# A change to a kernel

A Trainium2 kernel in raw Bass for eight cores. Each change is traced through the code before it is run; then its result is given, and at the end why.

## The inputs

The reference program's inputs, by name, type and shape, before any split over the cores:

~~~text
x: float32 [128, 32, 512]
itok_B_0_15: int32 [128]
itok_B_0_2: int32 [128]
L0_cond_weights: float32 [16, 32, 32]
L0_attn_w_qkv: float32 [6144, 512]
L0_attn_w_dense: float32 [512, 4096]
L0_cond2_W: float32 [512, 512]
L0_cond2_lora_A: float32 [5, 512, 32]
L0_cond2_lora_B_w: float32 [512, 32]
L0_ffn_qweight: int32 [512, 512]
L0_ffn_scale: float32 []
L0_ffn_zero_point: float32 []
L0_ffn_bias: float32 [512]
~~~

## The kernel

This version passes the check below. Parts that the changes do not touch are left out, as marked.

~~~python
from contextlib import ExitStack
import numpy as np
import concourse.bass as bass
from concourse import mybir
from concourse.alu_op_type import AluOpType as ALU
CORES = 8
P = 128
def build_program(nc, shapes):
    f32, f16, i32 = mybir.dt.float32, mybir.dt.float16, mybir.dt.int32
    ACT = mybir.ActivationFunctionType
    AX = mybir.AxisListType
    B, S, E, NCOND, NLAB, R, KV, G = shapes
    D = P
    TB = P // S
    TOK = B * S
    NT = TOK // P
    NC = E // P
    WT = G + 2 + NC
    VT, KT, QT, DT = 0, 1, 2, 2 + G
    PAIRS = WT // 2
    QKV_PAIRS = DT // 2
    GROUP = 6
    PROJ = G + 2
# ... lines 24 to 27 left out
    HL = ((0, 0), (0, 1), (1, 0))
# ... lines 29 to 31 left out
    x_cols = ext("x_cols", [P, NC, TOK])
    w_pairs = ext("w_pairs", [QKV_PAIRS, P, 2, E])
    w_qkv = ext("w_qkv", [KV - 1, P, DT, E])
# ... lines 35 to 42 left out
    out = nc.dram_tensor("out", [NC, P, TOK], f32, kind="ExternalOutput").ap()
# ... lines 44 to 46 left out
    with ctx:
# ... lines 48 to 51 left out
        tokens_memory = sb("tokens_memory", [P, DT, E])
        split_memory = sb("split_memory", [P, NC, E])
        WQ = [sb("WQ0", [P, DT, E]), sb("WQ1", [P, DT, E]), tokens_memory]
        WD = [sb("WD0", [P, NC, E]), sb("WD1", [P, NC, E]), split_memory]
        WS = [sb(f"WS{m}", [P, WT, 2, NC, P], f16) for m in range(2)]
        X2 = sb("X2", [P, NC, TOK])
        XN = tokens_memory[:, 0:NT, :]
        XB = XN.rearrange("p n e -> p (n e)").rearrange("p (c t) -> p c t", c=NC)
        CHL = sb("CHL", [P, 2, NC, TOK], f16)
        QHL = sb("QHL", [P, 2, B, G, S], f16)
        KHL = sb("KHL", [P, 2, B, S], f16)
        VHL = [sb(f"VHL{m}", [P, 2, NT, D], f16) for m in range(2)]
        PHL = sb("PHL", [P, 2, NT, G, S], f16)
        AHL = sb("AHL", [P, 2, G, TOK], f16)
        XHL = split_memory[:, :, :].rearrange("p c e -> p (c e)").bitcast(f16).rearrange("p (h c t) -> p h c t", h=2, c=NC)
# ... lines 67 to 76 left out
        FB = sb("FB", [P, NC, E])
        FQ = sb("FQ", [P, NC, E])
        fall = FQ[:, 0, :]
        M = sb("M", [P, NC, E])
        MHL = sb("MHL", [P, 2, NC, E], f16)
        LA = sb("LA", [P, NC, NLAB * R])
        LAHL = sb("LAHL", [P, 2, NC, NLAB * R], f16)
        LBN = PR[:, :, :].rearrange("p b s -> p (b s)").rearrange("p (c j) -> p c j", c=NC)
        LB = sb("LB", [P, E])
        BST = sb("BST", [P, E], f16)
        LOWM = sb("LOWM", [P, NT, NLAB, R])
        LOWF = sb("LOWF", [P, NT, R])
        LOWS = sb("LOWS", [P, NT, NJ, R], f16)
        LOWT = sb("LOWT", [P, TOK], f16)
        onehot = sb("onehot", [P, NT, NLAB])
        bias = sb("bias", [P, NC])
        fsc = cond[:, 2 * NT + 1:2 * NT + 3].bitcast(f32)
        mask = sb("mask", [P, S])
        ident = sb("ident", [P, P])
        ident16 = sb("ident16", [P, P], f16)
        xmaxs = sb("xmaxs", [P, 2])
        bounds = sb("bounds", [P, 8])
        gmax = [sb(f"gmax{m}", [P, GROUP]) for m in range(2)]
        gall = [sb(f"gall{m}", [P, P * GROUP]) for m in range(2)]
        wsc = [sb(f"wsc{j}", [P, 13]) for j in range(KV + 1)]
        wts = [sb(f"wts{j}", [P, 3]) for j in range(KV + 1)]
        fsum = sb("fsum", [P, 22])
        turn_in = [sb(f"turn_in{m}", [P, P]) for m in range(4)]
        turn_max = [sb(f"turn_max{m}", [P, 1]) for m in range(4)]
        turn_diag = [sb(f"turn_diag{m}", [P, 8]) for m in range(4)]
        ones = sb("ones", [P, P])
        xsc = sb("xsc", [P, 12])
        pP = [pb(f"pP{m}") for m in range(2)]
        pA = [pb(f"pA{m}") for m in range(2)]
        pD = [pb(f"pD{m}") for m in range(2)]
        pS = pb("pS")
        pT = pb("pT")
        pT16 = pT[:, :].bitcast(f16)
        pC = [*pP, pT, pS]
        pM = [*pA, *pD]
        pE = [pS, *pA, pT]
        pY = [*pP, *pA]
        pL = [pS, pD[1]]
        pTurn = [pT, pS, pS, pT]
        names = """wcond_in idx_in la_in lb_in bias_in xt_in out_done
            rows_ready pool_turn ident16_ready bd_clear bd_ready chain clear_done ones_ready
            xmax_ready cscale_ready c_done c_hi c_lo
            turn_ready turn_t turn_diag_ready turn_all turn_read
            group_max group_out group_in wscale_ready w1scale_ready d1scale_ready w0_hi w0_lo wq_hi wd_hi wq_scaled wd_scaled wq_lo wd_lo
            p_done p_hi p_lo s_done s_read s_sub exp_done p_full pr_hi pr_lo
            s_turned p_norm a_done a_hi a_lo d_done x2_done
            ffn_ready m_done m_copied f_part f_out f_in f_scaled m_hi m_lo onehot_ready
            x2_max x2_scaled x_hi x_lo xb_ready low_done low_sel low_full low_hi low_lo low_t lowt_copied
            y_done ot_ready""".split()
        s = {n: ctx.enter_context(nc.semaphore(n)) for n in names}
        gath_in = [ctx.enter_context(nc.semaphore(f"gath_in{n}")) for n in range(NT)]
        x_in = [ctx.enter_context(nc.semaphore(f"x_in{n}")) for n in range(2)]
        quant_in = [ctx.enter_context(nc.semaphore(f"quant_in{c}")) for c in range(NC)]
        base_in = [ctx.enter_context(nc.semaphore(f"base_in{c}")) for c in range(NC)]
        w_first = [ctx.enter_context(nc.semaphore(f"w_first{k}")) for k in range(QKV_PAIRS)]
        wq_in = [ctx.enter_context(nc.semaphore(f"wq_in{m}")) for m in range(3)]
        wd_in = [ctx.enter_context(nc.semaphore(f"wd_in{m}")) for m in range(3)]
        IDENT_TURN = 2
        out_parts = [(c, slice(0, TOK)) for c in range(NC - 1)] + [
            (NC - 1, slice(0, TOK // 2)), (NC - 1, slice(TOK // 2, TOK))]
        def pair32(i, k):
            if k < QKV_PAIRS:
                return WQ[i % 3][:, 2 * k:2 * k + 2, :]
            return WD[i % 3][:, 2 * k - DT:2 * k - DT + 2, :]
        def pair16(i, k, h):
            return WS[i % 2][:, 2 * k:2 * k + 2, h, :, :].rearrange("p r c d -> p r (c d)")
        def pair_scale(i, k):
            if k < QKV_PAIRS:
                return wts[i][:, min(k, 1):min(k, 1) + 1]
            return wts[i + 1][:, 2:3]
        def high_of_pair(i, k):
            if k >= QKV_PAIRS:
                return s["wd_hi"], i * (PAIRS - QKV_PAIRS) + k - QKV_PAIRS + 1
            return (s["w0_hi"], k + 1) if i == 0 else (s["wq_hi"], (i - 1) * QKV_PAIRS + k + 1)
        def scaled_pair(i, k):
            if k >= QKV_PAIRS:
                return s["wd_scaled"], i * (PAIRS - QKV_PAIRS) + k - QKV_PAIRS + 1
            return s["wq_scaled"], (i - 1) * QKV_PAIRS + k + 1
        def low_of_pair(i, k):
            if k >= QKV_PAIRS:
                return s["wd_lo"], i * (PAIRS - QKV_PAIRS) + k - QKV_PAIRS + 1
            return (s["w0_lo"], k + 1) if i == 0 else (s["wq_lo"], (i - 1) * QKV_PAIRS + k + 1)
        def group_parts(j):
            return sum((QKV_PAIRS if 1 < n < KV else 0) + (PAIRS - QKV_PAIRS if n != 2 else 0) for n in range(1, j + 1))
        def attention(i):
            return AHL if i < KV - 1 else QHL[:, :, :, :, :].rearrange("p h b g s -> p h (b g s)").rearrange(
                "p h (g t) -> p h g t", g=G)
        def pDense(i, c):
            return pP[3 - c] if i == KV - 2 and c >= 2 else pD[c % 2]
        turned_bank = pS[:, :].rearrange("p (b t) -> p b t", b=B)
        def chunked(ap):
            return ap.rearrange("p (c d) -> p c d", c=NC)
        block = ctx.enter_context(nc.Block())
        @block.sync
        def _(sp):
            def load_qkv(i):
                if i == 2:
                    sp.wait_ge(s["xmax_ready"], 2)
                    sp.wait_ge(s["c_done"], NT)
                if i >= 3:
                    sp.wait_ge(*low_of_pair(i - 3, QKV_PAIRS - 1))
                sp.dma_start(WQ[i % 3][:, :, :], w_qkv[i - 1]).then_inc(wq_in[i % 3], 16)
            def load_dense(i):
                if i >= 3:
                    sp.wait_ge(*low_of_pair(i - 3, PAIRS - 1))
                sp.dma_start(WD[i % 3][:, :, :], w_dense[i]).then_inc(wd_in[i % 3], 16)
            def load_fold(c):
                sp.dma_start(FQ[:, c, :].bitcast(i32), q_ffn[c]).then_inc(quant_in[c], 16)
                sp.dma_start(FB[:, c, :], w_base[c]).then_inc(base_in[c], 16)
            def load_first(k):
                sp.dma_start(pair32(0, k), w_pairs[k]).then_inc(w_first[k], 16)
            def group_rows_out(j):
                sp.wait_ge(s["group_max"], group_parts(j))
                sp.dma_start(group_rows[j], gmax[j % 2][:, :]).then_inc(s["group_out"], 16)
            def group_rows_in(j):
                sp.wait_ge(s["group_out"], 16 * j)
                if j >= 3:
                    sp.wait_ge(s["wscale_ready"], j)
                sp.dma_start(gall[j % 2][:, :], group_rows[j].rearrange("p c -> (p c)").unsqueeze(0).to_broadcast(
                    [P, P * GROUP])).then_inc(s["group_in"], 16)
            def spread_fold():
                sp.wait_ge(s["f_part"], 4)
                sp.dma_start(fold_rows_max, fsum[:, 0:4]).then_inc(s["f_out"], 16)
                sp.wait_ge(s["f_out"], 16)
                sp.dma_start(fall, fold_rows_max.rearrange("p c -> (p c)").unsqueeze(0).to_broadcast(
                    [P, P * 4])).then_inc(s["f_in"], 16)
            load_fold(0)
            load_fold(1)
            half = NT // 2
            for n in range(2):
                sp.dma_start(XN[:, n * half:(n + 1) * half, :], x_rows[n]).then_inc(x_in[n], 16)
            load_first(0)
            sp.wait_ge(s["pool_turn"], 1)
            load_fold(2)
            load_first(1)
            load_first(2)
            load_fold(3)
            load_qkv(1)
            load_dense(0)
            sp.dma_start(LBN[:, :, :], lora_b).then_inc(s["lb_in"], 16)
            load_dense(1)
            load_qkv(2)
            sp.dma_start(X2[:, :, :], x_cols).then_inc(s["xt_in"], 16)
            group_rows_out(1)
            group_rows_in(1)
            load_qkv(3)
            group_rows_out(2)
            group_rows_in(2)
            load_dense(2)
            sp.dma_start(LA[:, :, :], lora_a).then_inc(s["la_in"], 16)
            sp.dma_start(bias[:, :], ffn_bias).then_inc(s["bias_in"], 16)
            for i in range(1, KV):
                if i + 3 < KV:
                    load_qkv(i + 3)
                if i + 2 < KV:
                    load_dense(i + 2)
                if i + 2 <= KV:
                    group_rows_out(i + 2)
                    group_rows_in(i + 2)
                if i == 4:
                    spread_fold()
            for n, (c, tokens) in enumerate(out_parts):
                sp.wait_ge(s["ot_ready"], n + 1)
                sp.dma_start(out[c, :, tokens], XB[:, c, tokens]).then_inc(s["out_done"], 16)
            sp.wait_ge(s["out_done"], 16 * len(out_parts))
        @block.gpsimd
        def _(pool):
            turns = [0]
            def turn(ins):
                turns[0] += 1
# ... lines 252 to 283 left out
            for c in range(NC):
                pool.wait_ge(s["x2_done"], KV * NC - NC + c + 1)
                pool.tensor_scalar(XB[:, c, :], X2[:, c, :], bias[:, c:c + 1], None, ALU.add).then_inc(s["xb_ready"], 1)
        @block.scalar
        def _(act):
# ... lines 289 to 315 left out
            def attended(i, j):
                act.wait_ge(s["a_done"], i + 1)
                act.activation(attention(i)[:, 0, :, j * P:(j + 1) * P],
                               pE[j][:, :].rearrange("p (g t) -> p g t", g=G), ACT.Copy).then_inc(s["a_hi"], 1)
# ... lines 320 to 333 left out
            def folded_high(h):
                part = slice(h * NC // 2, (h + 1) * NC // 2)
                act.wait_ge(s["f_scaled"], 3)
                act.activation(MHL[:, 0, part, :], M[:, part, :], ACT.Copy, scale=fsum[:, 13:14]).then_inc(s["m_hi"], 1)
                if h == 0:
                    act.activation(LAHL[:, 0, :, :], LA[:, :, :], ACT.Copy, scale=fsum[:, 14:15]).then_inc(s["m_hi"], 1)
                else:
                    act.activation(BST[:, :], LB[:, :], ACT.Copy, scale=fsum[:, 15:16]).then_inc(s["m_hi"], 1)
# ... lines 342 to 344 left out
            for h in range(2):
                tiles = slice(h * NT // 2, (h + 1) * NT // 2)
                for n in range(NT)[tiles]:
                    act.wait_ge(gath_in[n], 16)
                for a in range(TB):
                    q = slice(a * S, (a + 1) * S)
# ... lines 351 to 374 left out
            for i in range(1, KV):
# ... lines 376 to 399 left out
                if i == 1:
                    for j in range(TB):
# ... lines 402 to 425 left out
            end = KV - 1
            for j in range(TB):
                attended(end, j)
            act.wait_ge(s["x2_scaled"], 1)
            for c in range(NC):
                act.wait_ge(s["x2_done"], end * NC + c + 1)
                act.activation(XHL[:, 0, c, :], X2[:, c, :], ACT.Copy, scale=xsc[:, 8:9]).then_inc(s["x_hi"], 1)
# ... lines 433 to 436 left out
            act.activation(LOWT[:, :], pT16[:, 0:TOK], ACT.Copy).then_inc(s["lowt_copied"], 1)
        @block.vector
        def _(dve):
# ... lines 440 to 445 left out
            def powers(src, power, inverse):
                yield dve.tensor_scalar(power, src, 1e-30, 2.0, ALU.max, ALU.mult)
                yield dve.tensor_scalar(power.bitcast(i32), power.bitcast(i32), 0x7F800000, None, ALU.bitwise_and)
                yield dve.tensor_scalar(inverse.bitcast(i32), power.bitcast(i32), -1.0, float(254 << 23),
                                        ALU.mult, ALU.add)
# ... lines 451 to 460 left out
            dve.tensor_scalar(rows[:, :], cond[:, 0:NT], float(S), cond[:, NT:NT + 1], ALU.mult, ALU.add).then_inc(s["rows_ready"], 1)
# ... lines 462 to 478 left out
            def group_max(i, k):
                j = i if k < QKV_PAIRS else i + 1
                column = 0 if k == 0 else k + 1
                if j >= 3 and k == (0 if j < KV else QKV_PAIRS):
                    dve.wait_ge(s["group_out"], 16 * (j - 2))
                pair_max(i, k, gmax[j % 2][:, column:column + 1]).then_inc(s["group_max"], 1)
# ... lines 485 to 500 left out
            def part_scales(j, a, b, ready):
# ... lines 502 to 505 left out
                dve.tensor_scalar(wts[j][:, a:b].bitcast(i32), sc[:, 3 + a:3 + b].bitcast(i32), -1.0, float((254 + 15) << 23),
                                  ALU.mult, ALU.add).then_inc(s[ready], 1)
# ... lines 508 to 542 left out
            def attended(i, j):
                dve.wait_ge(s["a_hi"], i * TB + j + 1)
                low(attention(i)[:, 1, :, j * P:(j + 1) * P], pE[j][:, :].rearrange("p (g t) -> p g t", g=G),
                    attention(i)[:, 0, :, j * P:(j + 1) * P], "a_lo", 1.0)
            def update(i, c):
                if i == 0 and c == 0:
                    dve.wait_ge(s["xt_in"], 16)
                dve.wait_ge(s["d_done"], i * NC + c + 1)
                dve.scalar_tensor_tensor(X2[:, c, :], pDense(i, c)[:, :], wsc[i + 1][:, 12:13], X2[:, c, :],
                                         ALU.mult, ALU.add).then_inc(s["x2_done"], 1)
            def spread(row):
                return row[:, :].unsqueeze(2).to_broadcast([P, B, S])
            def scores(i):
# ... lines 556 to 558 left out
                dve.tensor_tensor(S1[:, :, :], turned_bank,
                                  mask[:, :].unsqueeze(1).to_broadcast([P, B, S]), ALU.add).then_inc(s["s_read"], 1)
# ... lines 561 to 565 left out
            def probabilities(i):
                dve.wait_ge(s["exp_done"], i + 1)
                chained([dve.tensor_reduce(ssum[:, :], turned_bank, AX.X, ALU.add)])
# ... lines 569 to 584 left out
            chained([dve.tensor_scalar(bounds[:, 5:6].bitcast(i32), bounds[:, 4:5].bitcast(i32), -1.0,
                                       float(254 << 23), ALU.mult, ALU.add)])
            dve.tensor_scalar(bounds[:, 6:7], bounds[:, 5:6], SPLIT, None, ALU.mult).then_inc(s["cscale_ready"], 1)
            dve.tensor_scalar(wsc[0][:, 3:4], bounds[:, 2:3], 1.0, None, ALU.mult).then_inc(s["turn_read"], 1)
            chained([dve.tensor_scalar(wsc[0][:, 6:7].bitcast(i32), bounds[:, 2:3].bitcast(i32), -1.0,
                                       float(254 << 23), ALU.mult, ALU.add)])
            dve.tensor_scalar(wts[0][:, 0:1], wsc[0][:, 6:7], SPLIT, None, ALU.mult).then_inc(s["wscale_ready"], 1)
            dve.wait_ge(s["cscale_ready"], 1)
            def mixed_low(n):
                tile = slice(n * P, (n + 1) * P)
# ... lines 595 to 629 left out
                for l in range(NLAB):
                    dve.tensor_scalar(onehot[:, :, l], label[:, :], float(l), EVAC, ALU.is_equal, ALU.mult
                                      ).then_inc(s["onehot_ready"], 1)
            def folded_max(n, src):
                absmax(fsum[:, n:n + 1], src).then_inc(s["f_part"], 1)
            def folded_scales():
                largest, power, inverse = fsum[:, 4:7], fsum[:, 7:10], fsum[:, 10:13]
                both, common, undo = fsum[:, 16:17], fsum[:, 17:18], fsum[:, 18:19]
                dve.wait_ge(s["f_in"], 16)
                chained([dve.tensor_reduce(fsum[:, 19:21], fall.rearrange("q (p c) -> q c p", p=P)[:, 0:2, :],
                                           AX.X, ALU.max)])
                chained([dve.tensor_reduce(fsum[:, 5:7], fall.rearrange("q (p c) -> q c p", p=P)[:, 2:4, :],
                                           AX.X, ALU.max)])
                chained([dve.tensor_reduce(fsum[:, 4:5], fsum[:, 19:21], AX.X, ALU.max)])
                chained(powers(largest, power, inverse))
                chained([dve.tensor_scalar(both, power[:, 1:2], power[:, 2:3], 1.0 / (EVAC * SPLIT), ALU.mult, ALU.mult)])
                chained([dve.tensor_tensor(common, power[:, 0:1], both, ALU.max)])
                chained([dve.tensor_scalar(undo.bitcast(i32), common.bitcast(i32), -1.0, float(254 << 23), ALU.mult, ALU.add)])
                dve.tensor_scalar(fsum[:, 13:14], undo, SPLIT, None, ALU.mult).then_inc(s["f_scaled"], 1)
                dve.tensor_scalar(fsum[:, 14:15], inverse[:, 1:2], SPLIT, None, ALU.mult).then_inc(s["f_scaled"], 1)
                dve.tensor_scalar(fsum[:, 15:16], undo, power[:, 1:2], 1.0 / EVAC, ALU.mult, ALU.mult).then_inc(s["f_scaled"], 1)
            def folded_low(dst, src, high, scale):
                dve.scalar_tensor_tensor(dst, src, scale, high, ALU.mult, ALU.subtract).then_inc(s["m_lo"], 1)
            def folded_part(i):
                halves = [slice(0, NC // 2), slice(NC // 2, NC)]
                if i == 3:
                    dve.wait_ge(s["m_copied"], NC)
                    folded_max(0, flat(M[:, halves[0], :]))
                    dve.wait_ge(s["m_copied"], NC + 1)
                    folded_max(3, LB[:, :])
                if i == 4:
                    folded_max(1, flat(M[:, halves[1], :]))
                    dve.wait_ge(s["la_in"], 16)
                    folded_max(2, flat(LA[:, :, :]))
            def next_max(pairs):
                for pair in pairs:
                    if pair is not None:
                        group_max(*pair)
            def folded_lows(h):
                part = slice(h * NC // 2, (h + 1) * NC // 2)
                dve.wait_ge(s["m_hi"], 2 * h + 2)
                folded_low(MHL[:, 1, part, :], M[:, part, :], MHL[:, 0, part, :], fsum[:, 13:14])
                if h == 0:
                    folded_low(LAHL[:, 1, :, :], LA[:, :, :], LAHL[:, 0, :, :], fsum[:, 14:15])
                else:
                    low_rows = slice(P // 2, P)
                    folded_low(BST[low_rows, :], LB[low_rows, :], BST[low_rows, :], fsum[low_rows, 15:16])
            def first_step():
                for k in range(QKV_PAIRS):
                    if k == 2:
                        projected(0, QT)
                    pair_max(1, k, turn_in[2][:, k:k + 1]).then_inc(s["turn_ready"], 1)
                projected(0, QT + 1)
                spread_max(2, 3)
                scores_scales(0)
                group_max(0, QKV_PAIRS)
                second_scales()
                projected(0, QT + 2)
                group_max(0, QKV_PAIRS + 1)
                projected(0, QT + 3)
                group_max(2, 0)
                group_max(2, 1)
                scores(0)
                group_max(2, 2)
                projected(1, VT)
                projected(1, KT)
                probabilities(0)
                probabilities_low(0)
            def value_max():
                dve.wait_ge(s["p_done"], (KV - 1) * PROJ + VT + 1)
                absmax(turn_in[3][:, NC:NC + 1], pP[VT % 2][:, :]).then_inc(s["x2_max"], 1)
            def residual_max(c):
                dve.wait_ge(s["x2_done"], (KV - 2) * NC + c + 1)
                absmax(turn_in[3][:, c:c + 1], X2[:, c, :]).then_inc(s["x2_max"], 1)
            first_step()
            for i in range(1, KV):
                more = i + 1 < KV
                if i == KV - 1:
                    dve.wait_ge(s["p_hi"], i * PROJ + VT + 1)
                    value_max()
# ... lines 710 to 716 stand in the diff
                    ahead = [None, None, None, *ahead]
                folded_part(i)
                if i == 3:
                    one_hot()
                if i == KV - 2:
                    folded_scales()
# ... lines 723 to 734 stand in the diff
                    attended(i - 1, 1)
                if i == KV - 1:
                    attended(i - 1, 2)
                    attended(i - 1, 3)
                next_max(ahead[0:1] if i > 1 else [])
                projected(i, QT + 1)
                if i == 1:
                    for k in range(QKV_PAIRS, PAIRS):
                        pair_max(1, k, turn_in[1][:, k - QKV_PAIRS:k - QKV_PAIRS + 1]).then_inc(s["turn_ready"], 1)
                    attended(i - 1, 0)
                    attended(i - 1, 1)
                if i == KV - 1:
                    folded_lows(0)
                if more:
                    attended(i - 1, 2)
                if i > 1:
                    next_max(ahead[1:2])
                projected(i, QT + 2)
                if more:
                    attended(i - 1, 3)
                next_max(ahead[2:3] if i > 1 else [])
                if i == KV - 1:
                    folded_lows(1)
                projected(i, QT + 3)
                if i == 1:
                    next_max(ahead[0:1])
                    update(0, 0)
                    weight_scales(2, 2)
                elif i == 2:
                    weight_scales(3)
                else:
                    next_max(ahead[3:4])
                if more:
                    if i > 1:
                        update(i - 1, 0)
                    scores(i)
                    update(i - 1, 1)
                    if i == 1:
                        spread_max(1, 2, 0, 3)
                    next_max(ahead[1:2] if i == 1 else ahead[4:5] if i > 2 else ahead[3:5])
                    probabilities(i)
                    update(i - 1, 2)
                    probabilities_low(i)
# ... lines 778 to 784 stand in the diff
            probabilities(end)
            update(end - 1, 1)
            probabilities_low(end)
            residual_max(0)
            update(end - 1, 2)
            residual_max(1)
            for j in range(TB):
                attended(end, j)
            update(end - 1, NC - 1)
            for c in range(2, NC):
                residual_max(c)
# ... lines 796 to 801 stand in the diff
            dve.wait_ge(s["turn_read"], 8)
            chained([dve.tensor_scalar(xsc[:, 4:5], xsc[:, 3:4], wsc[KV][:, 12:13], EVAC * SPLIT * G * D,
                                       ALU.mult, ALU.mult)])
            chained([dve.tensor_tensor(xsc[:, 5:6], xsc[:, 4:5], xsc[:, 2:3], ALU.add)])
            chained(powers(xsc[:, 5:6], xsc[:, 6:7], xsc[:, 7:8]))
            dve.tensor_scalar(xsc[:, 8:9], xsc[:, 7:8], SPLIT, None, ALU.mult).then_inc(s["x2_scaled"], 1)
            dve.tensor_scalar(xsc[:, 9:10], xsc[:, 6:7], fsum[:, 17:18], SPLIT ** -2, ALU.mult, ALU.mult
# ... lines 809 to 815 stand in the diff
            dve.wait_ge(s["x_hi"], NC)
            dve.scalar_tensor_tensor(XHL[:, 1, NC - 1, :], X2[:, NC - 1, :], xsc[:, 8:9], XHL[:, 0, NC - 1, :],
                                     ALU.mult, ALU.subtract).then_inc(s["x_lo"], 1)
            dve.wait_ge(s["onehot_ready"], NLAB)
            for m in range(2):
                dve.wait_ge(s["low_done"], m + 1)
                tiles = slice(m * half, (m + 1) * half)
                dve.tensor_tensor(LOWM[:, tiles, :, :],
                                  pL[m][:, 0:half * NLAB * R].rearrange("p (n l r) -> p n l r", n=half, l=NLAB),
                                  onehot[:, tiles, :].unsqueeze(3).to_broadcast([P, half, NLAB, R]),
                                  ALU.mult).then_inc(s["low_sel"], 1)
            dve.wait_ge(s["low_sel"], 2)
            dve.tensor_reduce(LOWF[:, :, :], LOWM[:, :, :, :].rearrange("p n l r -> p n r l"), AX.X, ALU.add
                              ).then_inc(s["low_full"], 1)
# ... lines 830 to 838 stand in the diff
        def _(pe):
            mm = nc.tensor.matmul
            def fold(mc, between=None):
                pe.wait_ge(base_in[mc], 16)
                pe.wait_ge(s["ffn_ready"], mc + 1)
                for ic in range(NC):
                    last = mm(pM[ic][:, :], FB[:, mc, ic * P:(ic + 1) * P], FQ[:, mc, :],
                              start=(mc == 0), stop=(mc == NC - 1))
                    if mc == NC - 1:
                        last.then_inc(s["m_done"], 1)
                    if ic == 0 and between:
                        between()
            def turn(m):
                mm(pTurn[m][:, 0:P], turn_in[m][:, :], ident[:, :], start=True, stop=True).then_inc(s["turn_t"], 1)
            def spread(m, count, n=None):
                pe.wait_ge(s["turn_diag_ready"], n or m + 1)
                mm(pTurn[m][:, P:P + count], ones[:, :], turn_diag[m][:, 0:count], start=True, stop=True
                   ).then_inc(s["turn_all"], 1)
            def mix(n):
                pe.wait_ge(s["bd_ready"], TB * (n // (NT // 2) + 1))
                pe.wait_ge(x_in[n // (NT // 2)], 16)
                if n == 2:
                    pe.wait_ge(s["turn_read"], 1)
                for c in range(NC):
                    last = mm(pC[n][:, c * P:(c + 1) * P], XN[:, n, c * P:(c + 1) * P], bd[:, n, :], start=True, stop=True)
                last.then_inc(s["c_done"], 1)
            fold(0)
            fold(1)
            mix(0)
            mix(1)
            pe.wait_ge(s["pool_turn"], IDENT_TURN)
            pe.wait_ge(s["ones_ready"], 1)
            pe.wait_ge(s["turn_ready"], 3)
            turn(0)
            fold(2, lambda: spread(0, 3))
            mix(2)
            mix(3)
            def weights_split(i, k):
                pe.wait_ge(*high_of_pair(i, k))
                pe.wait_ge(*low_of_pair(i, k))
            def bank_free(i, t):
                if i * PROJ + t >= 2:
                    pe.wait_ge(s["p_lo"], i * PROJ + t - 1)
            def values(i):
                weights_split(i, VT // 2)
                bank_free(i, VT)
                for n in range(NT):
                    if i == 0:
                        pe.wait_ge(s["c_lo"], n + 1)
                    for c in range(NC):
                        for h, w in HL:
                            last = mm(pP[VT % 2][:, n * D:(n + 1) * D], CHL[:, h, c, n * P:(n + 1) * P],
                                      WS[i % 2][:, VT, w, c, :],
                                      start=(c == 0 and h + w == 0), stop=(c == NC - 1 and h == 1))
                last.then_inc(s["p_done"], 1)
            def project(i, t, between=None, chunk=NC // 2):
                weights_split(i, t // 2)
                bank_free(i, t)
                if i == 0:
                    pe.wait_ge(s["c_lo"], NT)
                for c in range(NC):
                    for w, h in HL:
                        last = mm(pP[t % 2][:, :], WS[i % 2][:, t, w, c, :], CHL[:, h, c, :],
                                  start=(c == 0 and w + h == 0), stop=(c == NC - 1 and w == 1))
                    if c == chunk and between:
                        between()
                last.then_inc(s["p_done"], 1)
            def scores(i):
                pe.wait_ge(s["p_lo"], (i + 1) * PROJ)
                if i > 0:
                    pe.wait_ge(s["a_lo"], (i - 1) * TB + 1)
                for n in range(NT):
                    for q, k in HL:
                        for j in range(TB):
                            b = n * TB + j
                            last = mm(pS[j * S:(j + 1) * S, n * P:(n + 1) * P], KHL[:, k, b, :],
                                      QHL[:, q, b, :, :].rearrange("p g t -> p (g t)"),
                                      start=(q + k == 0), stop=(q == 1))
                last.then_inc(s["s_done"], 1)
            def attend(i):
                if i == 0:
                    pe.wait_ge(s["m_copied"], NC + 1)
                if i == 1:
                    pe.wait_ge(s["turn_read"], 6)
                pe.wait_ge(s["pr_lo"], i + 1)
                for n in range(NT):
                    for v, p in HL:
                        for j in range(TB):
                            rows = slice(j * S, (j + 1) * S)
                            last = mm(pE[j][:, :].rearrange("p (g n s) -> p n g s", g=G, n=NT)[:, n, :, :],
                                      VHL[i % 2][rows, v, n, :], PHL[rows, p, n, :, :],
# ... lines 930 to 942 stand in the diff
                            for w in range(2):
# ... lines 944 to 953 stand in the diff
                for mc in range(NC):
                    last = mm(pT[:, :], LBN[:, mc, :], FQ[:, mc, :], start=(mc == 0), stop=(mc == NC - 1))
                last.then_inc(s["m_done"], 1)
            def turn_first():
                pe.wait_ge(s["turn_ready"], 5)
                turn(1)
            values(0)
            project(0, KT, turn_first)
            spread(1, 2)
            fold(3)
            def turn_second():
                pe.wait_ge(s["turn_read"], 3)
                pe.wait_ge(s["turn_ready"], 8)
                turn(2)
            project(0, QT)
            project(0, QT + 1)
            project(0, QT + 2, turn_second, 0)
            project(0, QT + 3, lambda: spread(2, 3), 0)
            fold_rows()
            pe.wait_ge(s["turn_read"], 5)
            scores(0)
            for i in range(1, KV):
                values(i)
                project(i, KT)
                if i > 1:
                    attend(i - 1)
                project(i, QT)
                project(i, QT + 1)
                if i == 1:
                    attend(i - 1)
                project(i, QT + 2)
                project(i, QT + 3)
                if i < KV - 1:
                    dense(i - 1, 0)
                    scores(i)
                    for c in range(1, NC):
                        if i == 1 and c == 2:
                            pe.wait_ge(s["a_lo"], TB)
                            pe.wait_ge(s["turn_ready"], 10)
                            mm(pTurn[0][:, 0:P], turn_in[1][:, :], ident[:, :], start=True, stop=True).then_inc(s["turn_t"], 1)
                        dense(i - 1, c)
                    if i == 1:
                        pe.wait_ge(s["turn_diag_ready"], 4)
                        mm(pTurn[0][:, P:P + 2], ones[:, :], turn_diag[1][:, 0:2], start=True, stop=True
                           ).then_inc(s["turn_all"], 1)
            end = KV - 1
            dense(end - 1, 0, [0])
            scores(end)
            dense(end - 1, 0, [1])
            dense(end - 1, 1)
            dense(end - 1, 2)
            dense(end - 1, 3, [0])
# ... lines 1006 to 1027 stand in the diff
                for ic in range(NC):
                    for h, w in HL:
                        last = mm(pL[n // 2][:, at:at + NLAB * R], XHL[:, h, ic, n * P:(n + 1) * P], LAHL[:, w, ic, :],
                                  start=(ic == 0 and h + w == 0), stop=(ic == NC - 1 and h == 1))
# ... lines 1032 to 1052 stand in the diff
    from concourse.bass_utils import run_bass_kernel_spmd
    x, w_qkv, w_dense = np.asarray(x), np.asarray(L0_attn_w_qkv), np.asarray(L0_attn_w_dense)
    B, S, E = x.shape
    lora_a = np.asarray(L0_cond2_lora_A)
    NLAB, _, R = lora_a.shape
    KV, G = 8, 4
    NC, BC = E // P, B // CORES
    NT, TB = BC * S // P, P // S
    def chunk_rows(a):
        return np.ascontiguousarray(a.reshape(NC, P, -1).transpose(1, 0, 2))
    def chunks(a):
        return np.ascontiguousarray(a.reshape(NC, P, -1))
    by_head = w_qkv.reshape(KV * (G + 2), P, E)
    q, k, v = by_head[:KV * G].reshape(KV, G, P, E), by_head[KV * G:KV * G + KV], by_head[KV * G + KV:]
    tiles = np.concatenate([v[:, None], k[:, None], q], axis=1)
    tiles = tiles.reshape(KV, G + 2, P, NC, P).transpose(0, 4, 1, 3, 2).reshape(KV, P, G + 2, E)
    dense = w_dense.reshape(NC, P, KV, G, P).transpose(2, 4, 0, 3, 1).reshape(KV, P, NC, E)
    def per_token(idx):
        return np.ascontiguousarray(np.repeat(idx.reshape(NT, TB), S, axis=1).T)
    def turned(a):
        return np.ascontiguousarray(a.reshape(NT, TB, -1).transpose(1, 0, 2).reshape(a.shape))
    shared = {
        "w_pairs": np.ascontiguousarray(tiles[0].reshape(P, (G + 2) // 2, 2, E).transpose(1, 0, 2, 3)),
        "w_qkv": np.ascontiguousarray(tiles[1:]),
        "w_dense": np.ascontiguousarray(dense),
        "w_cond": np.ascontiguousarray(np.asarray(L0_cond_weights)),
        "w_base": chunks(np.asarray(L0_cond2_W)),
        "q_ffn": chunks(np.asarray(L0_ffn_qweight).T),
        "lora_a": chunk_rows(lora_a.transpose(1, 0, 2).reshape(E, NLAB * R)),
        "lora_b": chunk_rows(np.tile(np.asarray(L0_cond2_lora_B_w), (1, P // R))),
        "ffn_bias": np.ascontiguousarray(np.asarray(L0_ffn_bias).reshape(NC, P).T),
    }
    affine = np.tile(np.array([[L0_ffn_scale, L0_ffn_zero_point]], dtype=np.float32).view(np.int32), (P, 1))
    position = np.tile(np.arange(S, dtype=np.int32), TB).reshape(P, 1)
    cond, label = np.asarray(itok_B_0_15), np.asarray(itok_B_0_2)
    in_maps = []
    for core in range(CORES):
        part = slice(core * BC, (core + 1) * BC)
        xc = x[part].reshape(BC * S, E)
        in_maps.append({**shared,
                        "x_rows": np.ascontiguousarray(xc.reshape(2, NT // 2, P, E).transpose(0, 2, 1, 3)),
                        "x_cols": chunk_rows(turned(x[part]).reshape(BC * S, E).T),
                        "cond_rows": np.concatenate([per_token(cond[part]), position,
                                                     per_token(turned(label[part])), affine], axis=1)})
    nc = bacc.Bacc("TRN2", target_bir_lowering=False, num_devices=1)
    build_program(nc, (BC, S, E, L0_cond_weights.shape[0], NLAB, R, KV, G))
    res = run_bass_kernel_spmd(nc, in_maps, core_ids=list(range(CORES)))
    parts = [turned(res.results[core]["out"].transpose(2, 0, 1).reshape(BC, S, E)) for core in range(CORES)]
    return np.concatenate(parts, axis=0)
~~~

## The check

Each version is built for the chip and then run in the instruction-level simulator with its race detector on. The run must end, and the outputs must be finite and agree with the reference within bounds. A version can fail by a data race, a semaphore race, a deadlock, NaN or inf, wrong values, a read of memory that it has not written, or a refusal by the build. The simulator fills memory that was never written with NaN and refuses most reads of bytes that still belong to an earlier tile.

## Change 1, to the kernel above

~~~diff
--- before.py
+++ after.py
@@ -710,7 +710,7 @@
                 if i > 1:
                     projected(i, VT)
                 if i == 2:
-                    group_max(2, QKV_PAIRS)
+                    group_max(3, QKV_PAIRS - 1)
                 ahead = [(i + 2, k) for k in range(QKV_PAIRS)] if i + 2 < KV else []
                 ahead += [(i + 1, k) for k in range(QKV_PAIRS, PAIRS)] if more and i > 1 else []
                 if i + 2 == KV:
@@ -723,12 +723,14 @@
                 if i > 1:
                     projected(i, KT)
                 if i == 2:
-                    group_max(2, QKV_PAIRS + 1)
+                    group_max(2, QKV_PAIRS)
                 if i > 2:
                     weight_scales(i + 1)
                 if i > 1:
                     attended(i - 1, 0)
                 projected(i, QT)
+                if i == 2:
+                    group_max(2, QKV_PAIRS + 1)
                 if i == 1:
                     weight_scales(1)
                 if i > 1:
@@ -778,7 +780,6 @@
                     update(i - 1, 3)
                     if i == 1:
                         second_dense_scale()
-                        next_max(ahead[2:3])
             end = KV - 1
             scores(end)
             update(end - 1, 0)
@@ -796,6 +797,7 @@
             end = KV - 1
             update(end, 0)
             spread_max(3, NC + 1, n=4)
+            update(end, 1)
             dve.wait_ge(s["turn_all"], 5)
             dve.tensor_reduce(xsc[:, 2:3], pTurn[3][:, P:P + NC], AX.X, ALU.max).then_inc(s["turn_read"], 1)
             dve.tensor_scalar(xsc[:, 3:4], pTurn[3][:, P + NC:P + NC + 1], 1.0, None, ALU.mult).then_inc(s["turn_read"], 1)
@@ -809,7 +811,8 @@
                               ).then_inc(s["x2_scaled"], 1)
             dve.wait_ge(s["x2_scaled"], 2)
             for c in range(1, NC):
-                update(end, c)
+                if c > 1:
+                    update(end, c)
                 dve.wait_ge(s["x_hi"], c)
                 dve.scalar_tensor_tensor(XHL[:, 1, c - 1, :], X2[:, c - 1, :], xsc[:, 8:9], XHL[:, 0, c - 1, :],
                                          ALU.mult, ALU.subtract).then_inc(s["x_lo"], 1)
@@ -830,9 +833,9 @@
             dve.wait_ge(s["low_hi"], 1)
             dve.tensor_tensor(LOWS[:, :, 1::2, :], LOWF[:, :, :].unsqueeze(2).to_broadcast([P, NT, 2, R]),
                               LOWS[:, :, 0::2, :], ALU.subtract).then_inc(s["low_lo"], 1)
-            for c, tokens in out_parts:
+            for n, (c, tokens) in enumerate(out_parts):
                 dve.wait_ge(s["xb_ready"], c + 1)
-                dve.wait_ge(s["y_done"], c + 1)
+                dve.wait_ge(s["y_done"], n + 1)
                 dve.scalar_tensor_tensor(XB[:, c, tokens], pY[c][:, tokens], xsc[:, 9:10], XB[:, c, tokens], ALU.mult, ALU.add
                                          ).then_inc(s["ot_ready"], 1)
         @block.tensor
@@ -930,13 +933,13 @@
                                       start=(v + p == 0), stop=(v == 1))
                 last.then_inc(s["a_done"], 1)
             def dense(i, c, pieces=range(2)):
+                spans = [slice(j * P, (j + 1) * P) for j in range(TB)] if (i, c) == (KV - 1, 0) else [slice(0, TOK)]
                 if 0 in pieces:
                     weights_split(i, (DT + c) // 2)
                     if i == KV - 1 and c < 2:
                         pe.wait_ge(s["x2_done"], i * NC + c - 3)
                     elif not (i == KV - 2 and c >= 2) and i * NC + c >= 2:
                         pe.wait_ge(s["x2_done"], i * NC + c - 1)
-                    spans = [slice(j * P, (j + 1) * P) for j in range(TB)] if (i, c) == (KV - 1, 0) else [slice(0, TOK)]
                     for j, tokens in enumerate(spans):
                         pe.wait_ge(s["a_hi"], (i + 1) * TB - len(spans) + j + 1)
                         for g in range(G):
@@ -944,10 +947,11 @@
                                 mm(pDense(i, c)[:, tokens], WS[i % 2][:, DT + c, w, g, :], attention(i)[:, 0, g, tokens],
                                    start=(j == 0 and g == 0 and w == 0), stop=False)
                 if 1 in pieces:
-                    pe.wait_ge(s["a_lo"], (i + 1) * TB)
-                    for g in range(G):
-                        last = mm(pDense(i, c)[:, :], WS[i % 2][:, DT + c, 0, g, :], attention(i)[:, 1, g, :],
-                                  start=False, stop=(g == G - 1))
+                    for j, tokens in enumerate(spans):
+                        pe.wait_ge(s["a_lo"], (i + 1) * TB - len(spans) + j + 1)
+                        for g in range(G):
+                            last = mm(pDense(i, c)[:, tokens], WS[i % 2][:, DT + c, 0, g, :], attention(i)[:, 1, g, tokens],
+                                      start=False, stop=(j == len(spans) - 1 and g == G - 1))
                     last.then_inc(s["d_done"], 1)
             def fold_rows():
                 pe.wait_ge(s["lb_in"], 16)
@@ -1006,22 +1010,27 @@
             attend(end)
             dense(end - 1, 3, [1])
             for c in range(NC):
-                dense(end, c)
-                if c == 0:
+                dense(end, c, [0])
+                if c == 1:
                     pe.wait_ge(s["x2_max"], NC + 1)
                     turn(3)
-                if c == 1:
+                if c == 2:
                     spread(3, NC + 1, 5)
-            def feed_forward(ic, oc):
-                for w, h in HL:
-                    last = mm(pY[oc][:, :], MHL[:, w, ic, oc * P:(oc + 1) * P], XHL[:, h, ic, :],
-                              start=(ic == 0 and w + h == 0), stop=(ic == NC - 1 and w == 1))
-                if ic == NC - 1:
-                    last.then_inc(s["y_done"], 1)
+                dense(end, c, [1])
+            y_parts = [[slice(0, TOK)]] * (NC - 1) + [[slice(0, TOK // 2), slice(TOK // 2, TOK)]]
+            def feed_forward(ic, oc, products=HL):
+                for tokens in y_parts[oc] if ic == NC - 1 else [slice(0, TOK)]:
+                    for w, h in products:
+                        last = mm(pY[oc][:, tokens], MHL[:, w, ic, oc * P:(oc + 1) * P], XHL[:, h, ic, tokens],
+                                  start=(ic == 0 and w + h == 0),
+                                  stop=(ic == NC - 1 and w == 1 and tokens == y_parts[oc][-1]))
+                    if ic == NC - 1 and HL[-1] in products:
+                        last.then_inc(s["y_done"], 1)
             pe.wait_ge(s["m_lo"], 4)
-            pe.wait_ge(s["x_lo"], 1)
-            for oc in range(NC):
-                feed_forward(0, oc)
+            for ic in range(2):
+                pe.wait_ge(s["x_lo"], ic + 1)
+                for oc in range(NC):
+                    feed_forward(ic, oc)
             pe.wait_ge(s["x_lo"], NC)
             for n in range(NT):
                 at = n % 2 * NLAB * R
@@ -1032,21 +1041,21 @@
                 if n % 2:
                     last.then_inc(s["low_done"], 1)
             for oc in range(NC):
-                feed_forward(1, oc)
+                feed_forward(2, oc)
             pe.wait_ge(s["low_lo"], 1)
             pe.wait_ge(s["ident16_ready"], 1)
             for n in range(NT):
                 last = nc.tensor.transpose(pT16[:, n * P:(n + 1) * P], LOWS[:, n, :, :].rearrange("p j r -> p (j r)"),
                                            ident16[:, :])
             last.then_inc(s["low_t"], 1)
+            def low_rank(oc):
+                mm(pY[oc][:, :], BST[:, oc * P:(oc + 1) * P], LOWT[:, :], start=False, stop=False)
             for oc in range(NC // 2):
-                feed_forward(2, oc)
+                feed_forward(NC - 1, oc, HL[:-1])
             pe.wait_ge(s["lowt_copied"], 1)
             for oc in range(NC):
-                if oc >= NC // 2:
-                    feed_forward(2, oc)
-                mm(pY[oc][:, :], BST[:, oc * P:(oc + 1) * P], LOWT[:, :], start=False, stop=False)
-                feed_forward(NC - 1, oc)
+                low_rank(oc)
+                feed_forward(NC - 1, oc, HL[-1:] if oc < NC // 2 else HL)
 def kernel(x, itok_B_0_15, itok_B_0_2, L0_cond_weights, L0_attn_w_qkv, L0_attn_w_dense, L0_cond2_W,
            L0_cond2_lora_A, L0_cond2_lora_B_w, L0_ffn_qweight, L0_ffn_scale, L0_ffn_zero_point, L0_ffn_bias):
     import concourse.bacc as bacc
~~~

### Trace

1. The hunks in order.
- DVE maxima: `group_max(3, QKV_PAIRS - 1)` replaces `group_max(2, QKV_PAIRS)` at the head of i = 2. The two calls (2,3) and (2,4) move later, and `next_max(ahead[2:3])` leaves the tail of i = 1. This touches gmax[1], group_max and group_out.
- `update(end, 1)` moves before the wait on turn_all 5, and the later loop skips c = 1. This touches X2, pD[1], d_done and x2_done.
- The output loop waits `y_done` n + 1 instead of c + 1.
- `dense` splits its low piece over spans for (7,0).
- The PE tail places turn(3) and spread(3) between dense pieces.
- `feed_forward` gains `products` and `y_parts`, and its trips are reordered (ic = 0 and 1 first, then low rank, 2, 3). This touches the banks in pY and y_done.

The sizes implied by the printed code are KV = 8, G = 4, NC = 4, NT = 4, TB = 4, TOK = 512, PAIRS = 5, QKV_PAIRS = 3.

2. Group maxima. Could the count 10 for j = 3 be reached by the wrong parts? `group_parts` gives j=1: 2, j=2: 5, j=3: 10. The DVE order is (0,3),(0,4) = 2; (2,0..2) = 5; (3,0),(3,1) = 7 in i = 1; then (3,2) = 8, (2,3) = 9, (2,4) = 10 in i = 2. The next call is `next_max(ahead[0:1])`, which is (4,0), after `attended(i - 1, 1)`, hence eleventh. The columns for j = 3 are 0, 2, 3, 4, 5, as before. The reuse guard of gmax[1] sits on k = 0, `dve.wait_ge(s["group_out"], 16 * (j - 2))`, and (3,0) is still first. The set and the guard agree.

3. Does the later tenth increment close a cycle? Sync stands in `group_rows_out(3)` until 10, having already issued load_qkv(4) and load_dense(3). Number 10 now follows `projected(2, QT)`, whose weights are those of step 2, scaled by weight_scales(2, 2) at i = 1. `weight_scales(3)`, the consumer of group 3, still follows projected(2, QT + 3). load_qkv(3) and load_dense(2) precede the group-3 wait in sync's program. No cycle among the printed lines; the Act splitting code is left out.

4. The moved `update(end, 1)`. It waits d_done >= 7*4 + 2 = 30. PE runs dense(7,0) whole (29), dense(7,1,[0]), turn(3), dense(7,1,[1]) (30), dense(7,2,[0]), spread(3), dense(7,2,[1]).
- turn(3) waits x2_max 5. Those increments follow update(6, 3), which waits d_done 28, given by `dense(end - 1, 3, [1])` earlier on PE.
- dense(7,2,[0]) waits x2_done 28 + 2 - 1 = 29, given by update(7, 0), which needs only d_done 29.
- spread(3) waits turn_diag_ready 5 from spread_max, before update(7, 1) on DVE.
- DVE waits turn_all 5 only after update(7, 1), whose d_done 30 needs none of it.
- dense(7,3,[0]) waits x2_done 30, now met early.

Every wait has an earlier supplier, so the reordering does not hang.

5. Banks in that tail. turn(3) writes pT, which is also pE[3]. Does attended(7, 3) still read it? dense(7,0,[1]) has waited a_lo up to 28 + 4 = 32 before turn(3) issues, and a_hi 32 as well, so both readers are complete. dense(7,1) leaves its group open in pD[1] meanwhile, and pT is a different bank, so no start flag clears its bits.

6. The span split of the low piece. For (7,0), a_lo waits are 29, 30, 31, 32, matching attended(7, j). The first pieces start only at j = 0, so other quarters meet cleared bits and overwrite, then accumulate. The second pieces use start=False. For other (i, c), one span gives a_lo >= (i + 1)*4, the old value. `spans` is now defined outside the first branch, so calls with [1] have it. The arithmetic holds.

7. The X split. x_hi for chunk 0 needs x2_done 29 and x2_scaled 1. In the loop c = 1 skips the update, waits x_hi 1 and writes the low half of chunk 0; c = 2 and 3 update first. The x2_done sequence stays 29, 30, 31, 32. Pool reads X2 chunk c at 28 + c + 1, after that chunk's last write. PE reads chunk 1 at x_lo 2, whose high half was waited as x_hi 2. Ordered.

8. Sums in pY. For each oc: ic = 0, 1, 2 give three products each. For oc 0 and 1, ic = 3 gives (0,0),(0,1) without increment, then low_rank and (1,0) with the increment. For oc 2 and 3, low_rank then all three. Only ic = 0's first product starts, so nothing is lost or doubled. y_done is 1, 2, 3 for oc 0..2, then two increments for oc 3.

9. The last oc. With `y_parts[3]` the PE runs three products on pY[3][:, 0:256], increments y_done to 4, and goes at once to three products on pY[3][:, 256:512]. pY[3] is pA[1], one bank of 512 fp32 on all partitions. On DVE, out_parts entry n = 3 is (3, 0:256): `dve.wait_ge(s["y_done"], n + 1)` passes at 4, then `scalar_tensor_tensor` reads pY[3][:, 0:256]. Does anything hold that read until the second half is written? The other wait, xb_ready 4, comes from Pool, whose work there reads only X2 and bias. PE has no wait between the halves. Formerly both parts of c = 3 waited y_done 4 after the whole bank was finished, which kept them apart.

10. Do disjoint columns make it safe? The Trainium skill's PSUM page says that a TensorE write and a VectorE read on one bank and quadrant at once raise a collision even with disjoint columns, and asks for guarding by bank. Both accesses span all four quadrants. Overlap in time is plausible: three 256-column products take about 320 ns on a warm array. From y_done 1 as zero, y_done 2 comes near 430 ns, y_done 3 near 1280, y_done 4 near 1810, and the last write near 2130. DVE, at roughly 660 ns per 512 PSUM elements, finishes its c = 2 operation near 1970 and then starts the read, inside the write window. The exact instant is uncertain, but no semaphore orders the pair.

11. Weighing. The maxima, the dense tail and the sums close by their counts. The remaining fault is the unguarded read of bank pA[1] while PE fills its other half, a PSUM bank conflict. The values themselves would be right if the accesses did not meet. The forecast is a data race; the residual doubt is whether the overlap is caught, since the bytes are disjoint.

Verdict before the run: it fails with a data race (chance of passing: 30 in 100).

### Result

The version failed with a data race.

~~~text
PsumBankConflict: PSUM bank conflict (core 0): DVE READ(pA1) and the earlier PE WRITE(pA1) both use PSUM bank 3, partitions 0-31, and nothing orders them: the earlier instruction is PE instruction #2205 and engine DVE is only synchronized with PE instructions through #2202.
Prior Instruction I-4016 :  PE Matmult out=[dt.float32@pA1_set+256:[[512, 128], [1, 256]]] in=[dt.float16@split_memory_set+1792:[[4096, 128], [1, 256]], dt.float16@MHL_set+3968:[[4096, 128], [1, 128]]] start_tensor_calc=False stop_tensor_calc=True tile_size=(128, 128) tile_position=(0, 0)  update:S[y_done]++1
Current Instruction I-1428 : DVE TensorScalarPtr wait:S[y_done]>=4 out=[dt.float32@tokens_memory_set+1536:[[3072, 128], [1, 256]]] in=[dt.float32@pA1_set:[[512, 128], [1, 256]], dt.float32@xsc_set+9:[[12, 128], [1, 1]], dt.float32@tokens_memory_set+1536:[[3072, 128], [1, 256]]] op0=AluOpType.mult reverse0=False op1=AluOpType.add reverse1=False apply_transpose=False is_tensor_scalar_addr=False is_scalar_tensor_tensor=True is_tensor_tensor_scan=False negate_second_output=False  update:S[ot_ready]++1
~~~

## Trying a fix

Step 9 found this: PE #2205 fills pA1+256 while DVE, synchronized only through #2202 by `S[y_done]>=4`, reads pA1 columns 0-255 in bank 3. The halves need separate banks. Ending the tail in pS keeps the early read, and pD[0] takes over pS's low-rank role.

~~~diff
--- before.py
+++ after.py
@@ -116,6 +116,6 @@
         pM = [*pA, *pD]
         pE = [pS, *pA, pT]
-        pY = [*pP, *pA]
-        pL = [pS, pD[1]]
+        pY = [*pP, *pA, pS]
+        pL = pD
         pTurn = [pT, pS, pS, pT]
         names = """wcond_in idx_in la_in lb_in bias_in xt_in out_done
@@ -837,5 +837,5 @@
                 dve.wait_ge(s["xb_ready"], c + 1)
                 dve.wait_ge(s["y_done"], n + 1)
-                dve.scalar_tensor_tensor(XB[:, c, tokens], pY[c][:, tokens], xsc[:, 9:10], XB[:, c, tokens], ALU.mult, ALU.add
+                dve.scalar_tensor_tensor(XB[:, c, tokens], pY[n][:, tokens], xsc[:, 9:10], XB[:, c, tokens], ALU.mult, ALU.add
                                          ).then_inc(s["ot_ready"], 1)
         @block.tensor
@@ -1020,9 +1020,8 @@
             y_parts = [[slice(0, TOK)]] * (NC - 1) + [[slice(0, TOK // 2), slice(TOK // 2, TOK)]]
             def feed_forward(ic, oc, products=HL):
-                for tokens in y_parts[oc] if ic == NC - 1 else [slice(0, TOK)]:
+                for j, tokens in enumerate(y_parts[oc]):
                     for w, h in products:
-                        last = mm(pY[oc][:, tokens], MHL[:, w, ic, oc * P:(oc + 1) * P], XHL[:, h, ic, tokens],
-                                  start=(ic == 0 and w + h == 0),
-                                  stop=(ic == NC - 1 and w == 1 and tokens == y_parts[oc][-1]))
+                        last = mm(pY[oc + j][:, tokens], MHL[:, w, ic, oc * P:(oc + 1) * P], XHL[:, h, ic, tokens],
+                                  start=(ic == 0 and w + h == 0), stop=(ic == NC - 1 and w == 1))
                     if ic == NC - 1 and HL[-1] in products:
                         last.then_inc(s["y_done"], 1)
@@ -1050,5 +1049,6 @@
             last.then_inc(s["low_t"], 1)
             def low_rank(oc):
-                mm(pY[oc][:, :], BST[:, oc * P:(oc + 1) * P], LOWT[:, :], start=False, stop=False)
+                for j, tokens in enumerate(y_parts[oc]):
+                    mm(pY[oc + j][:, tokens], BST[:, oc * P:(oc + 1) * P], LOWT[:, tokens], start=False, stop=False)
             for oc in range(NC // 2):
                 feed_forward(NC - 1, oc, HL[:-1])
~~~

The read at y_done 4 now meets a finished pA[1], since the later products write pS, read at count 5. PE has waited a_hi and a_lo 32 before reusing pS, and x_lo 4, hence x2_done 32, before the low-rank products enter pD[0]. Both halves get their own start and stop, and no count changes. The risk is a left-out use of pL or pS, or a second conflict that the first one hid. Chance of passing: 87 in 100.

The patched version passed the check.

The pass confirms that separate banks leave the early read ordered, and that the moves of pL to pD and of the last half to pS hold in the simulator; the patched version was not run on a chip. The patch cures the fault and gives up no part of the change. In exchange, the last chunk's products over ic 0 to 2 and its low-rank product are now split in two. Separate banks are not the only remedy: waiting for `y_done` 5 before either part of the last chunk is read would also order the pair, but it would take back the early read.

## Why change 1 failed

Step 10's bank rule decides the case: the message and the Trainium skill's PSUM page agree that accesses by two engines must be ordered by bank and quadrant, and that disjoint columns do not help. Before the change, both parts of the last chunk waited for `c + 1` = 4, and that count came only after products over the whole bank.

A chip is exposed too: by that page, an overlap raises PSUM_COLLISION and can give wrong data. Whether the two meet in time on a chip is not run.

The trace in hindsight. The forecast was right, by the reported cause. Step 9 decided it, by following the last oc to the early count, and step 10 supplied the bank rule. One detail of step 4 is false: it says the five `x2_max` increments follow `update(6, 3)`, but `value_max()`, `residual_max(0)` and `residual_max(1)` run before it and only the last two follow. The count 5 still needs `update(6, 3)` and so `d_done` 28, so the step's conclusion stands. The counts of steps 2, 4 and 6 hold on a recount: 2, 5, 10 group maxima; 29, 30 for `d_done`; 29 to 32 for `a_lo`. Step 10's nanoseconds are an estimate that the verdict did not need, since the missing order suffices. Step 3 leaves the Act splitting code open, because it is left out. The result settles step 11's doubt whether disjoint bytes are caught. The patched version keeps the other reorderings and passes, which supports the conclusions of steps 2 to 8 in the simulator only.

To carry over. When a change signals completion of part of a PSUM bank so another engine can read early, check whether TensorE still writes elsewhere in that same bank and quadrant. Disjoint columns do not separate the two; another bank, another quadrant, or a wait that covers the last such write does.
